# A change to a kernel

A Trainium2 kernel in raw Bass. Each change is traced through the code before it is run; then its result is given, and at the end why.

## The inputs

From the reference program:

~~~python
kernel_name = 'mk_sandwich_d2_jaxref_r8_c45b1c'
~~~

The reference program's inputs, by name, type and shape:

~~~text
L0_attn_X: float32 [2, 1024, 256]
L0_attn_Wq: float32 [256, 256]
L0_attn_bq: float32 [256]
L0_attn_Wk: float32 [256, 256]
L0_attn_bk: float32 [256]
L0_attn_Wv: float32 [256, 256]
L0_attn_bv: float32 [256]
L0_attn_Wo: float32 [256, 256]
L0_attn_bo: float32 [256]
L0_ffn_w_gate: int8 [256, 1024]
L0_ffn_w_up: int8 [256, 1024]
L0_ffn_w_down: int8 [1024, 256]
L0_ffn_s_gate: float32 [1024]
L0_ffn_s_up: float32 [1024]
L0_ffn_s_down: float32 [256]
L1_attn_W: float32 [256, 768]
L1_attn_b: float32 [768]
L1_ffn_w1: float32 [1024, 256]
L1_ffn_b1: float32 [1024]
L1_ffn_w2: float32 [256, 1024]
L1_ffn_b2: float32 [256]
~~~

## The kernel

This version passes the check below. Parts that the changes do not touch are left out, as marked.

~~~python
from contextlib import ExitStack
import numpy as np
from concourse import mybir
F32 = mybir.dt.float32
F16 = mybir.dt.float16
BF16 = mybir.dt.bfloat16
I8 = mybir.dt.int8
ALU = mybir.AluOpType
ACT = mybir.ActivationFunctionType
AX_X = mybir.AxisListType.X
P = 128
HEADS = 16
QUAD = 4
BANK = 512
EPS = 1e-5
QUANT_EPS = 1e-8
XS = 16.0
WS = 64.0
QS = 16.0
# ... lines 20 to 23 left out
    def __init__(self, sem, step=1):
        self.sem, self.step, self.count, self.value = sem, step, 0, {}
# ... lines 26 to 28 left out
def sandwich(nc, x_in, wq, wk, wv, wo, bqk, bv, bo, wg, wu, wd, sg, su, sd, w2, b2qkv, w1t, b1, w2t, b2, out):
    B, S, D = x_in.shape
    TOK = B * S
    NT = TOK // P
    CH = BANK
    TC = CH // P
    NC = TOK // CH
    CB = S // CH
    KC = D // P
    DH = D // HEADS
    INTER = 4 * wg.shape[1]
    FB = INTER // P
    NQ = HEADS // QUAD
    NQUADS = B * NQ
    KT = S // P
    NST = 3
    assert D == KC * P and DH * 8 == P and QUAD * 32 == P and CB == 2 and NC == 4
    whole = ExitStack()
    with whole:
        def sem(name):
            return whole.enter_context(nc.semaphore(name))
        def sb(stack, name, shape, dt):
            return stack.enter_context(nc.sbuf_tensor(name, shape, dt))
        def pb(stack, name, shape, dt):
# ... lines 53 to 61 stand in the diff
        wg16 = sb(whole, "wg16", [P, KC, INTER], F16)
        wu16 = sb(whole, "wu16", [P, KC, INTER], F16)
        wd16 = sb(whole, "wd16", [P, FB, D], F16)
        w1_16 = sb(whole, "w1_16", [P, KC, INTER], F16)
        w2_16 = sb(whole, "w2_16", [P, FB, D], F16)
        wl_hi = sb(whole, "wl_hi", [P, KC, 3 * D], F16)
        wl_lo = sb(whole, "wl_lo", [P, KC, 3 * D], F16)
        sg_sb = sb(whole, "sg_sb", [P, FB], F32)
        su_sb = sb(whole, "su_sb", [P, FB], F32)
        b1_sb = sb(whole, "b1_sb", [P, FB], F32)
# ... lines 72 to 77 stand in the diff
        y = sb(whole, "y", [P, TC, D], F32)
        t32 = y[:].rearrange("p i d -> p (i d)").rearrange("p (a c) -> p a c", a=2)
        stats_o = sb(whole, "stats_o", [P, TC, 6], F32)
        stats_x = sb(whole, "stats_x", [P, TC, 6], F32)
        mv_o = sb(whole, "mv_o", [P, TC, 2], F32)
        rstd_o = sb(whole, "rstd_o", [P, TC], F32)
        mv_x = sb(whole, "mv_x", [P, TC, 2], F32)
        rstd_x = sb(whole, "rstd_x", [P, TC], F32)
        scratch = nc.dram_tensor("qk_scratch", [HEADS, 4 * DH, TOK], F16, kind="Internal")
        den_scr = nc.dram_tensor("den_scratch", [NQUADS, QUAD, S], F32, kind="Internal")
        rec_scr = nc.dram_tensor("rec_scratch", [NQUADS, QUAD, S], F32, kind="Internal")
        x_loaded = [sem(f"x_loaded{c}") for c in range(NC)]
        qkv_w_loaded = sem("qkv_w_loaded")
        bqk_loaded = sem("bqk_loaded")
        wl_loaded = sem("wl_loaded")
# ... lines 93 to 98 stand in the diff
        pool_step = sem("pool_step")
        act_step = sem("act_step")
        v_ones = sem("v_ones")
        add3_made = sem("add3_made")
# ... lines 103 to 106 left out
        qk_stored = [[sem(f"qk_stored{c}_{m}") for m in range(D // P)] for c in range(NC)]
        steps = {"dve": 0, "pool": 0, "act": 0}
        step_sem = {"dve": dve_step, "pool": pool_step, "act": act_step}
        def then(engine, name, instruction):
            steps[name] += 1
            instruction.then_inc(step_sem[name], 1)
            engine.wait_ge(step_sem[name], steps[name])
        def ln_rows(dve, mv, stats, tiles):
            for i, t in enumerate(tiles):
                last = nc.vector.bn_stats(stats[:, i, :], t)
            then(dve, "dve", last)
            for i in range(len(tiles)):
                last = nc.vector.bn_aggr(mv[:, i, :], stats[:, i, :])
            return last
        life = ExitStack()
        VW = DH + 1
        assert (NQUADS - 1) % NST == 1
        LOADS = (((0, slice(0, 2 * DH)), (2 * DH, slice(0, DH))),
                 ((0, slice(2 * DH, 3 * DH)), (DH, slice(2 * DH, 4 * DH))))
        QK_ROWS, ROWS = 3 * DH, 3 * DH + 2
        HALF = P // 2
        stacks_of = {i: (sb(life, f"q_st{i}", [P, 2, S], F16), sb(life, f"k_st{i}", [P, 2, S], F16)) for i in (0, 2, 1)}
        q_st, k_st = ([stacks_of[i][n] for i in range(NST)] for n in range(2))
        v_aug = sb(life, "v_aug", [P, NT, HEADS * VW + 32 - VW], F32)
        behind = sb(life, "behind", [P, 4, P + HALF], BF16)
        pick = sb(life, "pick", [P, P + HALF], BF16)
        parts = sb(life, "parts", [P, 2, QUAD, KT, 4], F32)
# ... lines 134 to 139 stand in the diff
        b2_b = sb(life, "b2_b", [P, D], F32)
        wlf = sb(life, "wlf", [P, KC, 3 * D], F32)
        ps = pb(whole, "ps", [P, 8, BANK], F32)
        ph = ExitStack()
        w0_hi = sb(ph, "w0_hi", [P, KC, 3 * D], F16)
        w0_lo = sb(ph, "w0_lo", [P, KC, 3 * D], F16)
        w0f = attn[:, 0, 0:KC * 3 * D].rearrange("p (k n) -> p k n", k=KC)
        i8_words = attn[:, 0, 0:3 * 512].bitcast(mybir.dt.int32).rearrange("p (w n) -> p w n", w=3)
        i8 = i8_words.bitcast(I8)
        assert TOK == KC * INTER
        bqk_sb = sb(ph, "bqk_sb", [P, 4], F32)
        bqk16 = sb(ph, "bqk16", [P, 4], F32)
        bv_b = sb(ph, "bv_b", [P, D], F32)
# ... lines 153 to 157 left out
        xt_hi0 = sb(ph, "xt_hi0", [P, 2, KC, CH], F16)
        xt_lo0 = sb(ph, "xt_lo0", [P, 2, KC, CH], F16)
        qk16 = sb(ph, "qk16", [P, 2, 4, KC, CH], F16)
        ps_t = ps[:, 0:KC, :]
# ... lines 162 to 188 left out
        QC, NPROBS = CH // 2, 6
        CQ = S // QC
        probs = sb(ph, "probs", [P, NPROBS, QUAD, QC], F32)
# ... lines 192 to 197 left out
        KINDS = [([(t, 0, 4)], (slice(t, t + 1), 0)) for t in range(TC, KT)]
        KINDS += [([(t, 0, 2), (t + TC, TC, 2)], (slice(t, KT, TC), 1)) for t in (3, 2)]
        KINDS += [([(t, t // 2 * 2 if t < TC else TC + (t - TC) // 2 * 2, 1) for t in (1, 3, 5, 7)], (slice(1, KT, 2), 2))]
        KINDS += [([(t, t, 1) for t in range(TC * d, TC * (d + 1))], (slice(TC * d, TC * (d + 1)), 3)) for d in range(2)]
# ... lines 202 to 207 left out
        DIAGS = [u for u, (c, j) in enumerate(UNITS) if j >= QC // P * c]
        ENDS = [u for u, (c, j) in enumerate(UNITS) if c % 2 and j == QC // P * (c + 1) - 1]
        JOBS = [("q", 2, 3), ("v", 2, 1), ("q", 3, 0), ("q", 3, 1), ("v", 3, 0), ("q", 3, 2), ("q", 3, 3), ("v", 3, 1)]
        PIECES_AT = {job: (4 * n + 4, 4 * n + 6) for n, job in enumerate(JOBS)}
        ROUND = "PVPSSVPSPSVPVPSSVPVSPSVSPVSPVVSPSVPSVSPVSPVSPVVSSPVPVSPVVS"
# ... lines 213 to 218 stand in the diff
        max_made = sem("max_made")
        max_read = sem("max_read")
        max_full = sem("max_full")
        max_turned = sem("max_turned")
# ... lines 223 to 226 left out
        exp_done = sem("exp_done")
        masked = sem("masked")
# ... lines 229 to 236 left out
        attn_in = [sem(f"attn_in{i}") for i in range(2)]
# ... lines 238 to 247 left out
        life.close()
        ph = whole
        NH, NA = 6, 4
        xt_hi = sb(ph, "xt_hi2", [P, 2, KC, CH], F16)
        xt_lo = sb(ph, "xt_lo2", [P, 2, KC, CH], F16)
        h_lo = sb(ph, "h_lo", [P, 2, FB, CH], F16)
        h_hi = sb(ph, "h_hi", [P, 2, FB, CH], F16)
        act_out = sb(ph, "act_out", [P, NA, CH], F32)
        h32 = sb(ph, "h32", [P, NH, CH], F32)
        qt = sb(ph, "qt", [P, KC, TOK], F32)
        kt32 = sb(ph, "kt32", [P, 2, CH], F32)
        sums = sb(ph, "sums", [P, 4, KC, NC], F32)
        tot = sb(ph, "tot", [P, B, 4, KC], F32)
        y_l = sb(ph, "y_l", [P, TC, D], F32)
# ... lines 262 to 264 left out
        sq_junk = sb(ph, "sq_junk", [P, CH], BF16)
        kv_junk = sb(ph, "kv_junk", [P, CH], BF16)
        ps_slot = [ps[:, 4 + 2 * i:6 + 2 * i, :].rearrange("p a n -> p (a n)") for i in range(2)]
        ps_blk = [ps[:, 2 * i:2 * i + 2, :] for i in range(2)]
        ORDER = []
# ... lines 270 to 277 stand in the diff
                "DOWN1:2.3 LOW2:0 DOWN1:3.0 DOWN1:3.1 SCALE1:2 STAT1:2 ADD1:2 LNN2:1 LNS2:2 SCALE1:3 DOWN1:3.2 STAT1:3 "
                "QKV:0.0 LOW2:1 DOWN1:3.3 TURN2:1 KV:0 QKV:0.1 QKV:0.2 QKV:1.0 LNN2:2 ADD1:3 QKV:1.1 QKV:1.2 TURN2:2 "
                "LNS2:3 QKV:2.0 BACK:0 TURN2:3 KV:1 QKV:2.1 LOW2:2 LNN2:3 FACTOR:0 QKV:2.2 STAT2:0 LOW2:3 QKV:3.0 ADD2:0 "
                "KV:2 LNS3:0 STAT2:1 BACK:1 LNN3:0 ADD2:1 QKV:3.1 QKV:3.2 KV:3 LOW3:0 FACTOR:1 TURN3:0 LNS3:1 UP:0.0 "
                "STAT2:2 BACK:2 UP:0.1 UP:0.2 LNN3:1 ADD2:2 LNS3:2 LOW3:1 TURN3:1 UP:0.3 BACK:3 STAT2:3 UP:1.0 LNN3:2 "
                "UP:1.1 ADD2:3 UP:1.2 LNS3:3 TURN3:2 UP:1.3 DOWN3:0.0 DOWN3:0.1 DOWN3:0.2 LOW3:2 LNN3:3 STAT3:0 UP:2.0 "
                "DOWN3:0.3 UP:2.1 TURN3:3 ADD3:0 UP:2.2 UP:2.3 DOWN3:1.0 DOWN3:1.1 DOWN3:1.2 UP:3.0 DOWN3:1.3 UP:3.1 "
                "LOW3:3 DOWN3:2.0 STAT3:1 UP:3.2 UP:3.3 DOWN3:2.1 ADD3:1 DOWN3:2.2 DOWN3:2.3 DOWN3:3.0 STAT3:2 DOWN3:3.1 "
                "DOWN3:3.2 STAT3:3.0 DOWN3:3.3 ADD3:2 STAT3:3.1 STAT3:3.2 ADD3:3.0 ADD3:3.1 ADD3:3.2 ").split():
            kind, at = word.split(":")
# ... lines 288 to 294 stand in the diff
        TILED = ("WO", "DOWN1", "DOWN3")
        slot_use = {s[0:2]: n for n, s in enumerate(s for s in ORDER if s[0] in SLOTTED and s[2:] in ((), (0,)))}
        filled = {s[0:2]: n + 1 for n, s in enumerate(
            s for s in ORDER if s[0] in SLOTTED and s[2:] == ((TC - 1,) if s[0] in TILED else ()))}
        NPAIR = {"GU": FB, "QKV": 3, "UP": FB // 2}
        BLOCKED = [s for s in ORDER if s[0] in NPAIR]
        pair_use = {s: n for n, s in enumerate(BLOCKED)}
        def numbered(*kinds):
            return {s: n for n, s in enumerate(s for s in ORDER if s[0].rstrip("0123") in kinds)}
        PARTS = (slice(0, 2), slice(2, 3), slice(3, 4))
        outs, lns, turns = numbered("STAT"), numbered("LNN"), numbered("TURN")
        adds = {("STAT" + s[0][-1], *s[1:]): n + 1 for s, n in numbered("ADD").items()}
        def part_of(s):
            return slice(0, TC) if len(s) == 2 else PARTS[s[2]]
        LATE_ADDS = [s for s in ORDER if s[0] == "ADD3" and s[1] >= NC // 2]
        scaled = {("STAT3", *s[1:]): n + 1 for n, s in enumerate(LATE_ADDS)}
# ... lines 311 to 314 left out
        HIDDEN = [(s[0], s[1], f) for s in BLOCKED if s[0] != "QKV"
                  for f in ((s[2],) if s[0] == "GU" else (2 * s[2], 2 * s[2] + 1))]
        hidden = {key: m for m, key in enumerate(HIDDEN)}
        hiddens = {s: n for n, s in enumerate(dict.fromkeys(key[0:2] for key in HIDDEN))}
        BEFORE = {"LNS1": "STAT0", "LNS2": "STAT1", "LNS3": "STAT2", "GU": "TURN1", "QKV": "TURN2", "UP": "TURN3",
                  "STAT0": "WO", "STAT1": "DOWN1", "STAT2": "BACK", "STAT3": "DOWN3", "DOWN1": "GU", "DOWN3": "UP"}
# ... lines 321 to 324 left out
        for s in ORDER:
            if s[0] in ("ADD0", "ADD2"):
                freed[(BEFORE["STAT" + s[0][-1]], *s[1:])] = x_final, adds[("STAT" + s[0][-1], *s[1:])]
            elif s[0] == "SCALE1" or s[0] == "ADD3" and s not in LATE_ADDS or s[0].startswith("LOW"):
                last_reads += 1
                source = "TURN" + s[0][-1] if s[0].startswith("LOW") else BEFORE["STAT" + s[0][-1]]
# ... lines 331 to 349 left out
        def high_half(engine, m):
            n = hiddens[HIDDEN[m][0:2]]
            engine.wait_ge(h32_done, m + 1)
            if n >= 2 and HIDDEN[m][2] == 0:
                engine.wait_ge(slot_made, down_made[n - 2])
            nc.scalar.activation(h_hi[:, n % 2, HIDDEN[m][2], :], h32[:, m % NH, :], ACT.Copy).then_inc(hi_done, 1)
        slot_made = sem("slot_made")
        pair_made = sem("pair_made")
        out_stats = sem("out_stats")
        out_rstd = sem("out_rstd")
# ... lines 360 to 396 left out
        with nc.Block() as block:
            @block.sync
            def _(sp):
                def stacks(i, *which):
# ... lines 401 to 409 left out
                    rows = scratch[g * QUAD:(g + 1) * QUAD, :, b * S:(b + 1) * S].rearrange("(p f) r t -> f r p t", f=2)
# ... lines 411 to 421 left out
                def store_den(i):
                    sp.wait_ge(o_copied, CB * (i + 1))
                    sp.dma_start(den_scr[i], o_sb[DH:P:32, i % 2, :]).then_inc(den_out, 16)
# ... lines 425 to 436 left out
                def gather(i):
                    sp.wait_ge(attn_done, i + 1)
                    b, g = divmod(i, NQ)
                    for h in range(QUAD):
                        k, row = divmod((QUAD * g + h) * DH, P)
                        sp.dma_start(attn[row:row + DH, k, b * S:(b + 1) * S], o_sb[32 * h:32 * h + DH, i % 2, :])\
                            .then_inc(attn_in[i % 2], 16)
# ... lines 444 to 446 left out
                def store_qk(c, blocks):
                    for u in blocks:
                        m = u // 2
                        heads = scratch[m * P // DH:(m + 1) * P // DH, :, c * CH:(c + 1) * CH]
                        for a, made in ((2 * (u % 2), qk_hi), (2 * (u % 2) + 1, qk_lo)):
                            sp.wait_ge(made, 4 * c + u + 1)
                            sp.dma_start(heads[:, a * DH:(a + 1) * DH, :], qk16[:, c % 2, a, m, :]).then_inc(qk_stored[c][m], 16)
# ... lines 454 to 459 left out
                for dst, src in ((sg_sb, sg), (su_sb, su), (b1_sb, b1), (bl_sb, b2qkv)):
                    sp.dma_start(dst[:], src).then_inc(small_loaded, 16)
                for dst, src in ((sd_b, sd), (b2_b, b2)):
                    sp.dma_start(dst[:], src.partition_broadcast(P)).then_inc(small_loaded, 16)
                sp.dma_start(wo_sb[:], wo.rearrange("(k p) n -> p k n", p=P)).then_inc(wo_loaded, 16)
# ... lines 465 to 498 left out
                for s in ORDER:
                    if s[0] == "ADD3":
                        n += 1
                        sp.wait_ge(x_final, adds[("STAT3", *s[1:])])
                        tiles = slice(TC * s[1] + part_of(s).start, TC * s[1] + part_of(s).stop)
                        dst = out.rearrange("b (n p) d -> p (b n) d", p=P)[:, tiles, :]
                        sp.dma_start(dst, x[:, tiles, :]).then_inc(stored, 16)
                sp.wait_ge(stored, 16 * n)
            @block.tensor
            def _(pe):
                def take_slot(s):
                    n = slot_use[s[0:2]]
                    if n == 0:
                        pe.wait_ge(max_out, NQUADS)
                        pe.wait_ge(max_read, NQUADS * MAXES)
                    elif n == 3:
                        pe.wait_ge(o_copied, CB * NQUADS)
# ... lines 516 to 518 left out
                def take_pair(key):
                    if pair_use[key] >= 2:
                        pe.wait_ge(*pair_freed[pair_use[key] - 2])
                    elif pair_use[key] == 0:
                        pe.wait_ge(exp_done, NU * NQUADS)
                    return pair_of(key)
                def blocks(s, halves):
                    par = turns[(BEFORE[s[0]], s[1])] % 2
                    ps = take_pair(s)
                    for i, (terms, col) in enumerate(halves):
                        cols = slice(col * P, (col + 1) * P)
                        jobs = [(w, r, k) for k in range(KC) for w, r in terms]
                        for j, (w, r, k) in enumerate(jobs):
                            last = nc.tensor.matmul(ps[:, i, :], w[:, k, cols], r[:, par, k, :],
                                                    start=j == 0, stop=j == len(jobs) - 1)
                    last.then_inc(pair_made, 1)
# ... lines 535 to 551 stand in the diff
                    kind, c = s[0:2]
                    if kind == "WO":
                        project(s)
                    elif kind.startswith("TURN"):
                        ps = take_slot(s)
                        pe.wait_ge(xn_ready, turns[s] + 1)
                        for i in range(TC):
                            for k in range(KC):
                                last = nc.tensor.transpose(ps[:, k * CH + i * P:k * CH + (i + 1) * P],
                                                           xn[:, turns[s] % 2, i, k * P:(k + 1) * P], ident[:])
                        last.then_inc(slot_made, 1)
                    elif kind in ("GU", "UP", "QKV"):
# ... lines 564 to 566 left out
                        if kind == "GU":
                            blocks(s, [([(w, xt_hi), (w, xt_lo)], f) for w in (wg16, wu16)])
                        elif kind == "UP":
# ... lines 570 to 572 left out
                    elif kind in ("DOWN1", "DOWN3"):
                        n, w = hiddens[(BEFORE[kind], c)], wd16 if kind == "DOWN1" else w2_16
# ... lines 575 to 579 left out
                        to = tile_of((kind, c), i)
                        if kind == "DOWN3":
                            nc.tensor.matmul(to, add3[:], bias3[:, 1, :], start=True, stop=False)
                        for f in range(FB):
                            for h in (h_hi, h_lo):
                                last = nc.tensor.matmul(to, h[:, n % 2, f, i * P:(i + 1) * P], w[:, f, :],
                                                        start=kind == "DOWN1" and f == 0 and h is h_hi,
# ... lines 587 to 589 left out
                        if i == TC - 1:
                            last.then_inc(slot_made, 1)
                    elif kind == "BACK":
# ... lines 593 to 598 left out
                        last.then_inc(slot_made, 1)
                def masks(out, half):
                    rows = slice(half * HALF, (half + 1) * HALF)
# ... lines 602 to 605 left out
                def piece_pair(i, n):
# ... lines 607 to 624 left out
                    for t, first, count in blocks:
                        for half in range(2):
                            rows = slice(half * HALF, half * HALF + QK_ROWS)
# ... lines 628 to 643 left out
                def scores(i, u):
# ... lines 645 to 655 left out
                    to = scores_at(u, n % 2)
                    for pair in range(2):
                        for h in range(2):
                            rows = slice(h * HALF, h * HALF + ROWS)
# ... lines 660 to 662 left out
                def product(i, u):
# ... lines 664 to 667 left out
                    if n == 0:
                        pe.wait_ge(v_ones, 2)
                        pe.wait_ge(wsum_done, 1)
                    if u in DIAGS:
                        pe.wait_ge(masked, i * len(DIAGS) + DIAGS.index(u) + 1)
                    if j == 0 and c % 2 == 0 and n:
                        pe.wait_ge(o_copied, i * CB + c // 2)
# ... lines 675 to 703 left out
                def make_qk(c, u, between=0):
# ... lines 705 to 712 left out
                    terms = [(w, r, k) for k in range(KC) for w, r in ((w0_hi, hi), (w0_hi, lo), (w0_lo, hi))]
# ... lines 714 to 718 left out
                def make_v(c, half, between=0):
                    if 2 * c + half:
                        pe.wait_ge(v_done, 2 * c + half)
                    hi, lo = xt_hi0[:, c % 2], xt_lo0[:, c % 2]
                    for i in range(2):
                        if i:
                            pieces(between)
                        rows = slice((2 * half + i) * P, (2 * half + i + 1) * P)
                        terms = [(r, w, k) for k in range(KC) for r, w in ((hi, w0_hi), (hi, w0_lo), (lo, w0_hi))]
# ... lines 728 to 752 left out
                def multiply(n):
# ... lines 754 to 756 left out
                    elif n == EARLY_TURN - LAG:
                        stage(FIRST[-2])
                for i in range(NQUADS):
                    at = {"S": 0, "P": 0, "V": -LAG}
                    for step in ROUND:
                        if step == "S":
                            scores(i, at[step])
                        elif step == "P":
                            pieces(issued[0] + 2)
                        elif i or at[step] >= 0:
                            multiply(i * NU + at[step])
                        at[step] += 1
                for n in range(NQUADS * NU - LAG, NQUADS * NU):
                    multiply(n)
                for s in LATE:
                    stage(s)
            @block.scalar
            def _(act):
# ... lines 775 to 781 stand in the diff
                            act.wait_ge(pair_made, before + 1)
                        nc.scalar.activation(xt_hi[:, turns[s] % 2].rearrange("p k n -> p (k n)"), slot_of(s),
                                             ACT.Copy).then_inc(turn_hi, 1)
                    elif kind == "GU":
                        f, m = s[2], hidden[s]
                        if m == 0:
                            act.wait_ge(pv_done, NU * NQUADS)
# ... lines 789 to 792 left out
                        nc.scalar.activation(act_out[:, m % NA, :], pair_of(s)[:, 0, :], ACT.Silu,
                                             scale=sg_sb[:, f:f + 1]).then_inc(silu_done, 1)
                    elif kind == "UP":
                        act.wait_ge(pair_made, pair_use[s] + 1)
                        for f in (2 * s[2], 2 * s[2] + 1):
# ... lines 798 to 800 left out
                            nc.scalar.activation(h32[:, m % NH, :], src, ACT.Gelu,
                                                 bias=b1_sb[:, f:f + 1], scale=1.0 / XS).then_inc(h32_done, 1)
                            if f == 0:
                                act.wait_ge(slot_made, down_made[n - 2])
                            nc.scalar.activation(h_hi[:, n % 2, f, :], src, ACT.Gelu,
                                                 bias=b1_sb[:, f:f + 1], scale=1.0 / XS).then_inc(hi_done, 1)
                    elif kind == "QKV" and s[2] < 2:
                        f = s[2]
                        act.wait_ge(pair_made, pair_use[s] + 1)
                        for i in range(2):
                            bias = bl_sb[:, 2 * f + i:2 * f + i + 1]
                            src = pair_of(s)[:, i, :]
                            if f == 0:
                                nc.scalar.activation(qt[:, i, c * CH:(c + 1) * CH], src, ACT.Identity, bias=bias, scale=sc)
# ... lines 815 to 823 left out
                    elif s in LATE_ADDS:
                        stat = ("STAT3", *s[1:])
                        rstd = moments(s)[2]
                        act.wait_ge(out_rstd, outs[stat] + 1)
                        if len(s) == 2:
                            act.wait_ge(x_final, adds[("STAT3", c - 1)])
                        for i in range(part_of(s).start, part_of(s).stop):
                            last = nc.scalar.activation(scaled_in(s)[:, i, :], tile_of(("DOWN3", c), i), ACT.Copy,
                                                        scale=rstd[:, i:i + 1])
# ... lines 833 to 836 left out
                def scale_max(i):
# ... lines 838 to 840 left out
                    nc.scalar.activation(max_scaled[:], ps_m[0:QUAD * KT, max_slot(i, MAXES), 0:P], ACT.Copy,
                                         scale=-1.0 / (QS * QS)).then_inc(max_out, 1)
                def copy_out(n):
                    i, c = divmod(n, CB)
                    act.wait_ge(pv_done, i * NU + ENDS[c] + 1)
                    if i >= 2 and c == 0:
                        act.wait_ge(attn_in[i % 2], 16 * QUAD * (i // 2))
                    nc.scalar.activation(o_sb[:, i % 2, c * CH:(c + 1) * CH], ps_o, ACT.Copy).then_inc(o_copied, 1)
                for n, w in enumerate((wq, wk, wv)):
                    act.dma_start(w0f[:, :, n * D:(n + 1) * D], w.rearrange("(k p) n -> p k n", p=P)).then_inc(qkv_w_loaded, 16)
# ... lines 851 to 853 left out
                nc.scalar.activation(w0_hi[:], w0f, ACT.Copy, scale=WS).then_inc(w0_hi_done, 1)
                def high(c):
# ... lines 856 to 859 left out
                    nc.scalar.activation(xt_hi0[:, c % 2], ps_t, ACT.Copy).then_inc(xt_hi_done, 1)
                def weight_sum(i):
                    act.wait_ge(tern_loaded, 32)
                    then(act, "act", nc.scalar.activation(below[:], w12f[:, i, :], ACT.Abs, accum_out=wsum[:, i:i + 1]))
                def widen(n, dst):
                    act.wait_ge(i8_loaded, 48)
                    nc.scalar.activation(dst[:].rearrange("p a b -> p (a b)"), i8[:, n, :], ACT.Copy).then_inc(i8_cast, 1)
                high(0)
                act.wait_ge(bq_done, 1)
                for c in range(NC):
                    for u in range(4):
# ... lines 871 to 874 left out
                        nc.scalar.activation(t32[:, n % 2, :], ps_q[u % 2], ACT.Identity,
                                             bias=bqk16[:, 2 * a + m:2 * a + m + 1], scale=QS / (XS * WS)).then_inc(qk_t32, 1)
# ... lines 877 to 879 left out
                        nc.scalar.activation(qk16[:, c % 2, 2 * a, m, :], t32[:, n % 2, :], ACT.Copy).then_inc(qk_hi, 1)
# ... lines 881 to 884 left out
                        elif (c, u) == (2, 3):
                            weight_sum(1)
                        elif (c, u) == (3, 0):
                            act.wait_ge(wl_loaded, 16)
                            nc.scalar.activation(wl_hi[:], wlf[:], ACT.Copy, scale=WS).then_inc(wl_hi_done, 1)
                        elif (c, u) == (3, 1):
                            widen(0, wg16)
                        elif (c, u) == (3, 2):
                            widen(1, wu16)
                widen(2, wd16)
                act.wait_ge(wsum_all, 1)
                nc.scalar.activation(thr[:, 0, :], ps_w, ACT.Copy, scale=1.0 / (D * INTER)).then_inc(wsum_done, 1)
# ... lines 897 to 908 stand in the diff
                            act.wait_ge(pv_done, n - NPROBS + 1)
                        act.wait_ge(scores_made, n + 1)
                        nc.scalar.activation(probs[:, n % NPROBS].rearrange("p (a h) n -> p a h n", a=2)[:, :, :, 0:w],
                                             scores_at(u, n % 2), ACT.Exp, scale=0.25 / (QS * QS)).then_inc(exp_done, 1)
                        if n == EARLY_TURN:
# ... lines 914 to 917 left out
                copy_out(copied)
                act.wait_ge(scales_made, 3)
                nc.scalar.activation(table[:], sg_sb[:, 0:1], ACT.Silu)
                for s in LATE:
# ... lines 922 to 929 stand in the diff
                        last = nc.gpsimd.tensor_scalar(dst, dst, scale, None, ALU.mult)
                    last.then_inc(done, 1)
                def stage(s):
                    kind, c = s[0:2]
                    if kind == "NORM":
                        normalise(NQUADS - 1)
                    elif kind.startswith("STAT"):
# ... lines 937 to 943 stand in the diff
                            then(pool, "pool", nc.gpsimd.tensor_tensor(owes[:, part], mv[:, part, 0], dst[:, part], ALU.mult))
                            nc.gpsimd.tensor_tensor(owed[:, tiles], owed[:, tiles], owes[:, part], ALU.add).then_inc(owed_done, 1)
                            pool.wait_ge(owed_done, 3 * NC + scaled[s] if s in scaled else outs[s] + 1)
                    elif kind.startswith("LNS"):
                        pool.wait_ge(x_stats, lns[("LNN" + kind[-1], c)] + 1)
                        rstd(mv_x[:, :, 1], rstd_x[:], XS, x_rstd)
                    elif kind == "FACTOR":
                        b = c
                        pool.wait_ge(q_done, 4 * CB * (b + 1))
                        pool.wait_ge(k_done, 2 * CB * (b + 1))
                        t = tot[:, b]
                        then(pool, "pool", nc.gpsimd.tensor_tensor(t[:, 0:3], sums[:, 0:3, :, CB * b], sums[:, 0:3, :, CB * b + 1],
                                                                   ALU.add))
                        half = minus_half[:, 0:2 * KC].rearrange("p (a k) -> p a k", a=2)
                        then(pool, "pool", nc.gpsimd.tensor_tensor(t[:, 0:2], t[:, 0:2], half, ALU.pow))
                        then(pool, "pool", nc.gpsimd.tensor_tensor(t[:, 2], t[:, 2], bl_sb[:, 2 * KC:3 * KC], ALU.mult))
                        then(pool, "pool", nc.gpsimd.tensor_tensor(t[:, 1], t[:, 1], t[:, 0], ALU.mult))
                        pool.wait_ge(kv_done, 2 * CB * (b + 1))
                        then(pool, "pool", nc.gpsimd.tensor_tensor(t[:, 3], sums[:, 3, :, CB * b], sums[:, 3, :, CB * b + 1], ALU.add))
                        then(pool, "pool", nc.gpsimd.tensor_tensor(t[:, 3], t[:, 3], t[:, 2], ALU.add))
                        nc.gpsimd.tensor_tensor(t[:, 3], t[:, 3], t[:, 1], ALU.mult).then_inc(factor_done, 1)
                    for m in LOW.get(s, ()):
                        n, f = hiddens[HIDDEN[m][0:2]], HIDDEN[m][2]
                        pool.wait_ge(hi_done, m + 1)
                        if n >= 2 and f == 0:
                            pool.wait_ge(slot_made, down_made[n - 2])
                        nc.gpsimd.tensor_tensor(h_lo[:, n % 2, f, :], h32[:, m % NH, :], h_hi[:, n % 2, f, :],
                                                ALU.subtract).then_inc(lo_done, 1)
                def normalise(i):
                    pool.wait_ge(rec_in[i % 2], 16 * QUAD * (i // 2 + 1))
                    pool.wait_ge(o_copied, CB * (i + 1))
                    nc.gpsimd.tensor_tensor(o_sb[:, i % 2, :], o_sb[:, i % 2, :], rec_b[:, i % 2, :], ALU.mult).then_inc(attn_done, 1)
                then(pool, "pool", nc.gpsimd.memset(ident[:], 0.0))
# ... lines 977 to 982 left out
                then(pool, "pool", nc.gpsimd.memset(add3[:], 0.0))
                for n in range(3):
                    nc.gpsimd.memset(add3[32 * n:32 * n + 1, :], 1.0).then_inc(add3_made, 1)
# ... lines 986 to 988 left out
                def rstd_of(c):
# ... lines 990 to 993 left out
                    then(pool, "pool", nc.gpsimd.tensor_scalar(r, mv0[:, c % 2, :, 1], EPS, None, ALU.add))
                    then(pool, "pool", nc.gpsimd.tensor_tensor(r, r, minus_half[:, 0:TC], ALU.pow))
                    nc.gpsimd.tensor_scalar(r, r, XS, None, ALU.mult).then_inc(rstd_done, 1)
# ... lines 997 to 1000 left out
                then(pool, "pool", nc.gpsimd.memset(behind[:], 0.0))
                nc.gpsimd.affine_select(out=behind[:], in_=behind[:], compare_op=ALU.is_ge, fill=-BIG, base=0,
                                        pattern=[[0, 4], [-1, P + HALF]], channel_multiplier=1).then_inc(masks_made, 1)
                then(pool, "pool", nc.gpsimd.memset(pick[:], 0.0))
                for half in range(2):
# ... lines 1006 to 1012 stand in the diff
                    then(pool, "pool", nc.gpsimd.tensor_copy(bias3[:, n, :], b[:]))
                    then(pool, "pool", nc.gpsimd.tensor_tensor(rest[:, n, :], b[:], bias3[:, n, :], ALU.subtract))
                    then(pool, "pool", nc.gpsimd.tensor_copy(bias3[32:64, n, :], rest[32:64, n, :]))
                    then(pool, "pool", nc.gpsimd.tensor_copy(bias3[64:96, n, :], rest[64:96, n, :]))
                    then(pool, "pool", nc.gpsimd.tensor_tensor(rest[64:96, n, :], rest[64:96, n, :], bias3[64:96, n, :],
                                                               ALU.subtract))
                    nc.gpsimd.tensor_copy(bias3[64:96, n, :], rest[64:96, n, :]).then_inc(bias_made, 1)
# ... lines 1020 to 1022 left out
                for c in range(NC):
                    for u in range(4):
# ... lines 1025 to 1028 left out
                        nc.gpsimd.tensor_tensor(qk16[:, c % 2, 2 * a + 1, m, :], t32[:, n % 2, :], qk16[:, c % 2, 2 * a, m, :],
                                                ALU.subtract).then_inc(qk_lo, 1)
                        if (c, u) == (2, 3):
                            pool.wait_ge(small_loaded, 112)
                            nc.gpsimd.tensor_scalar(sg_sb[:], sg_sb[:], 1.0 / XS, None, ALU.mult).then_inc(scales_made, 1)
                            nc.gpsimd.tensor_scalar(su_sb[:], su_sb[:], FS / XS, None, ALU.mult).then_inc(scales_made, 1)
                            nc.gpsimd.tensor_scalar(sd_b[:], sd_b[:], 1.0 / FS, None, ALU.mult).then_inc(scales_made, 1)
                        elif (c, u) == (3, 0):
                            pool.wait_ge(act_step, 2)
                            bias_parts(0, bo_b)
                        elif (c, u) == (3, 2):
                            bias_parts(1, b2_b)
                pool.wait_ge(wsum_done, 1)
                then(pool, "pool", nc.gpsimd.tensor_scalar(thr[:, 0, :], thr[:, 0, :], QUANT_EPS, None, ALU.max))
                then(pool, "pool", nc.gpsimd.tensor_scalar(thr[:, 1, :], thr[:, 0, :], -0.5, None, ALU.mult))
                nc.gpsimd.tensor_scalar(thr[:, 0, :], thr[:, 0, :], 0.5, None, ALU.mult).then_inc(thr_made, 1)
                def split_max(i):
# ... lines 1046 to 1049 left out
                    then(pool, "pool", nc.gpsimd.tensor_copy(hi, max_scaled[:]))
                    nc.gpsimd.tensor_tensor(lo, max_scaled[:], hi, ALU.subtract).then_inc(max_split, 1)
                    pool.wait_ge(max_split, i + 1)
                split_max(0)
                for i in range(NQUADS):
                    for k, u in enumerate(DIAGS):
                        n = i * NU + u
                        if i == 0 and k == TC:
# ... lines 1058 to 1063 stand in the diff
                            for s in FIRST:
                                stage(s)
                        pool.wait_ge(exp_done, n + 1)
                        tri = probs[:, n % NPROBS, :, 0:P]
                        nc.gpsimd.affine_select(out=tri, in_=tri, compare_op=ALU.is_ge, fill=0.0, base=0,
                                                pattern=[[0, QUAD], [1, P]], channel_multiplier=-1).then_inc(masked, 1)
# ... lines 1070 to 1073 left out
            @block.vector
            def _(dve):
                def stage(s):
                    kind, c = s[0:2]
# ... lines 1078 to 1083 stand in the diff
                        dve.wait_ge(x_final, sum(t[0].startswith("ADD") for t in ORDER[:ORDER.index(s)]))
                        row = sd_b[:].unsqueeze(1).broadcast_to([P, TC, D])
                        nc.vector.tensor_tensor(y[:], slot_of(source).rearrange("p (i d) -> p i d", d=D), row,
                                                ALU.mult).then_inc(slot_free, 1)
                    elif kind.startswith("STAT"):
                        source = (BEFORE[kind], c)
                        part = part_of(s)
                        stats, mv, _ = moments(s)
                        if len(s) == 3 and s[2] + 1 < len(PARTS):
                            dve.wait_ge(part_made, s[2] + 1)
                        else:
                            dve.wait_ge(slot_made, filled[source])
# ... lines 1096 to 1098 left out
                        src = [tile_of(source, i) for i in range(part.start, part.stop)]
                        if kind == "STAT1":
                            dve.wait_ge(*freed[source])
                            src = [y[:, i, :] for i in range(TC)]
                        ln_rows(dve, mv[:, part], stats[:, part], src)\
                            .then_inc(out_stats, 1)
                    elif kind.startswith("ADD"):
                        stat = ("STAT" + kind[-1], *s[1:])
                        source = (BEFORE[stat[0]], *s[1:])
                        part = part_of(s)
                        src = y if kind == "ADD1" else slot_of(source[0:2]).rearrange("p (i d) -> p i d", d=D)
                        dve.wait_ge(out_rstd, outs[stat] + 1)
                        dve.wait_ge(out_stats, outs[stat] + 1)
                        if kind == "ADD3":
# ... lines 1113 to 1115 left out
                            else:
                                for i in range(TC):
                                    last = nc.vector.tensor_scalar(y[:, i, :], src[:, i, :], mv_o[:, i, 0:1], rstd_o[:, i:i + 1],
                                                                   ALU.subtract, ALU.mult)
# ... lines 1120 to 1136 left out
                    elif kind.startswith("LNN"):
                        dve.wait_ge(x_rstd, lns[s] + 1)
                        dve.wait_ge(x_stats, lns[s] + 1)
                        if lns[s] >= 2:
                            dve.wait_ge(slot_made, xn_turned[lns[s] - 2])
# ... lines 1142 to 1145 left out
                    elif kind.startswith("LOW"):
# ... lines 1147 to 1149 left out
                        nc.vector.tensor_tensor(xt_lo[:, par].rearrange("p k n -> p (k n)"), slot_of(turn),
                                                xt_hi[:, par].rearrange("p k n -> p (k n)"), ALU.subtract).then_inc(slot_free, 1)
                    elif kind == "KV":
                        v_blocks = ("QKV", c, 2)
                        dve.wait_ge(pair_made, pair_use[v_blocks] + 1)
                        for i in range(2):
# ... lines 1156 to 1158 left out
                            nc.vector.tensor_tensor_reduce(kv_junk[:], pair_of(v_blocks)[:, i, :], kt32[:, i, :], 1.0 / (XS * WS), 0.0,
                                                           ALU.mult, ALU.add, sums[:, 3, i, c:c + 1]).then_inc(kv_done, 1)
# ... lines 1161 to 1167 left out
                    for m in GATED.get(s, ()):
                        f = HIDDEN[m][2]
                        if m == 0:
                            dve.wait_ge(pv_done, NU * NQUADS)
# ... lines 1172 to 1174 left out
                        nc.vector.scalar_tensor_tensor(h32[:, m % NH, :], pair_of(HIDDEN[m])[:, 1, :], su_sb[:, f:f + 1],
                                                       act_out[:, m % NA, :], ALU.mult, ALU.mult).then_inc(h32_done, 1)
                def maxima(i, n):
# ... lines 1178 to 1182 left out
                    dst = parts[:, i % 2, h, tiles, slot]
                    src = ps_m[:, max_slot(i, n), :].rearrange("p (a k) -> p a k", a=dst.shape[1])
                    nc.vector.tensor_reduce(dst, src, axis=AX_X, op=ALU.max).then_inc(max_read, 1)
# ... lines 1186 to 1218 left out
                def low(c):
# ... lines 1220 to 1223 left out
                    nc.vector.tensor_tensor(xt_lo0[:, c % 2], ps_t, xt_hi0[:, c % 2], ALU.subtract).then_inc(xt_lo_done, 1)
                def copy_v(c, half):
                    dve.wait_ge(v_made, 2 * c + half + 1)
# ... lines 1227 to 1238 left out
                nc.vector.scalar_tensor_tensor(w0_lo[:].rearrange("p a b -> p (a b)"), w0f.rearrange("p a b -> p (a b)"),
                                               WS, w0_hi[:].rearrange("p a b -> p (a b)"),
                                               ALU.mult, ALU.subtract).then_inc(w0_done, 1)
                low(0)
                dve.wait_ge(bqk_loaded, 32)
                nc.vector.tensor_scalar(bqk16[:], bqk_sb[:], QS, None, ALU.mult).then_inc(bq_done, 1)
# ... lines 1245 to 1304 left out
~~~

## The check

Each version is built for the chip and then run in the instruction-level simulator with its race detector on. The run must end, and the outputs must be finite and agree with the reference within bounds. A version can fail by a data race, a semaphore race, a deadlock, NaN or inf, wrong values, a read of memory that it has not written, or a refusal by the build. The simulator fills memory that was never written with NaN and refuses most reads of bytes that still belong to an earlier tile. The race detector takes semaphore waits and drains, with what follows from them, as order. Queue order serves between TensorE's matmuls and transposes, except in the row-tile case below; on another engine it does not order a compute instruction's write after an earlier compute instruction's read, whatever the distance. It also counts as data races, when nothing orders them, two engines on one PSUM bank and 32-partition quadrant, reads included; two matmuls from different row tiles of one tiling mode into one bank and quadrant; and two Pool instructions in which different Q7 cores both read or both write the same 16 partitions, the cores being counted from each operand's start partition. A wait on an engine's compute instruction covers its earlier compute instructions. Most reads of SBUF or PSUM bytes last written under another tensor's name are refused, padding included.

## Change 1, to the kernel above

~~~diff
--- before.py
+++ after.py
@@ -53,9 +53,11 @@
             return stack.enter_context(nc.psum_tensor(name, shape, dt))
         x = sb(whole, "x", [P, NT, D], F32)
         ident = sb(whole, "ident", [P, P], F32)
-        wo_sb = sb(whole, "wo_sb", [P, KC, D], F32)
+        wo_hi = sb(whole, "wo_hi", [P, KC, D], F16)
+        wo_lo = sb(whole, "wo_lo", [P, KC, D], F16)
         bias3 = sb(whole, "bias3", [P, 2, D], BF16)
         add3 = sb(whole, "add3", [P, P], BF16)
+        add3_o = sb(whole, "add3_o", [P, P], BF16)
         owed = sb(whole, "owed", [P, NT], F32)
         table = sb(whole, "table", [P, 1], F32)
         owes = sb(whole, "owes", [P, TC], F32)
@@ -72,6 +74,8 @@
         bl_sb = sb(whole, "bl_sb", [P, 3 * KC], F32)
         sd_b = sb(whole, "sd_b", [P, D], F32)
         attn = sb(whole, "attn", [P, KC, TOK], F32)
+        attn_hi = sb(whole, "attn_hi", [P, 2, KC, CH], F16)
+        attn_lo = sb(whole, "attn_lo", [P, 2, KC, CH], F16)
         thr = sb(whole, "thr", [P, 2, 2], F32)
         minus_half = sb(whole, "minus_half", [P, 8], F32)
         xn = sb(whole, "xn", [P, 2, TC, D], F32)
@@ -93,6 +97,11 @@
         i8_loaded = sem("i8_loaded")
         tern_loaded = sem("tern_loaded")
         wo_loaded = sem("wo_loaded")
+        wo_hi_made = sem("wo_hi_made")
+        wo_lo_made = sem("wo_lo_made")
+        add3_o_made = sem("add3_o_made")
+        attn_high = sem("attn_high")
+        attn_split = sem("attn_split")
         small_loaded = sem("small_loaded")
         consts = sem("consts")
         dve_step = sem("dve_step")
@@ -134,6 +143,7 @@
         rowmax = sb(life, "rowmax", [P, 2, QUAD, KT], F32)
         max_scaled = sb(life, "max_scaled", [QUAD * KT, P], F32)
         max_hl = sb(life, "max_hl", [QUAD * KT, 2, 2, P], F16)
+        wo_sb = sb(life, "wo_sb", [P, KC, D], F32)
         w12f = sb(life, "w12f", [P, 2, KC * INTER], F32)
         below = sb(life, "below", [P, KC * INTER], F16)
         bo_b = sb(life, "bo_b", [P, D], F32)
@@ -213,6 +223,7 @@
         assert [ROUND.count(kind) for kind in "SPV"] == [NU, len(PAIRS), NU]
         LEAD = 6
         LAG = 4
+        HIGH_AT, LOW_AT, WO_AT = (6, 13), (4, 6), 8
         MAX_AT = 16
         SPLIT_AT = min(u for u in DIAGS if u >= MAX_AT)
         stacks_in = [sem(f"stacks_in{i}") for i in range(NST)]
@@ -270,8 +281,8 @@
         for word in (
                 "WO:0.0 WO:0.1 WO:0.2 WO:0.3 STAT0:0 ADD0:0 LNS1:0 LNN1:0 TURN1:0 LOW1:0 GU:0.0 GU:0.1 WO:1.0 WO:1.1 "
                 "RECIP:7 GU:0.2 WO:1.2 STAT0:1 WO:1.3 GU:0.3 NORM:7 GU:0.4 ADD0:1 LNS1:1 GU:0.5 GU:0.6 GU:0.7 TURN1:1 "
-                "WO:2.0 LNN1:1 LOW1:1 WO:2.1 WO:2.2 GU:1.0 GU:1.1 WO:2.3 GU:1.2 DOWN1:0.0 STAT0:2 DOWN1:0.1 DOWN1:0.2 "
-                "DOWN1:0.3 WO:3.0 ADD0:2 LNS1:2 GU:1.3 SCALE1:0 LNN1:2 STAT1:0 GU:1.4 ADD1:0 WO:3.1 WO:3.2 GU:1.5 STAT0:3 "
+                "HALF:2 WO:2.0 LNN1:1 LOW1:1 WO:2.1 WO:2.2 GU:1.0 GU:1.1 WO:2.3 GU:1.2 DOWN1:0.0 STAT0:2 DOWN1:0.1 DOWN1:0.2 "
+                "DOWN1:0.3 HALF:3 WO:3.0 ADD0:2 LNS1:2 GU:1.3 SCALE1:0 LNN1:2 STAT1:0 GU:1.4 ADD1:0 WO:3.1 WO:3.2 GU:1.5 STAT0:3 "
                 "WO:3.3 TURN1:2 GU:1.6 LOW1:2 GU:1.7 GU:2.0 GU:2.1 GU:2.2 ADD0:3 GU:2.3 DOWN1:1.0 DOWN1:1.1 GU:2.4 LNS1:3 "
                 "LNN1:3 DOWN1:1.2 GU:2.5 LNS2:0 TURN1:3 GU:2.6 GU:2.7 LOW1:3 DOWN1:1.3 GU:3.0 SCALE1:1 LNN2:0 STAT1:1 "
                 "GU:3.1 GU:3.2 TURN2:0 ADD1:1 GU:3.3 GU:3.4 GU:3.5 DOWN1:2.0 GU:3.6 LNS2:1 DOWN1:2.1 GU:3.7 DOWN1:2.2 "
@@ -288,7 +299,7 @@
             ORDER.append((kind, *(int(n) for n in at.split("."))))
         LAST = NU * (NQUADS - 1)
         EARLY_TILE = {LAST - LAG + i: i for i in range(TC)}
-        EARLY_TURN = LAST + 16
+        EARLY_TURN = LAST + 17
         FIRST, LATE = ORDER[:TC + 6], ORDER[TC + 6:]
         assert FIRST[0][0] == "WO" and FIRST[-2][0] == "TURN1"
         SLOTTED = ("WO", "TURN1", "DOWN1", "TURN2", "BACK", "TURN3", "DOWN3")
@@ -535,17 +546,19 @@
                 def project(s):
                     c, i = s[1:3]
                     if i == 0:
+                        pe.wait_ge(add3_o_made, 3)
                         pe.wait_ge(add3_made, 3)
                         pe.wait_ge(bias_made, 2)
-                        pe.wait_ge(wo_loaded, 16)
-                        for arrived in attn_in:
-                            pe.wait_ge(arrived, 16 * QUAD * (NQ // 2) * (c // CB + 1))
+                        pe.wait_ge(wo_hi_made, 1)
+                        pe.wait_ge(wo_lo_made, 1)
+                        pe.wait_ge(attn_split, c + 1)
                         take_slot(s)
-                    rows = slice((TC * c + i) * P, (TC * c + i + 1) * P)
+                    rows = slice(i * P, (i + 1) * P)
                     to = slot_of(s)[:, i * D:(i + 1) * D]
-                    nc.tensor.matmul(to, add3[:], bias3[:, 0, :], start=True, stop=False)
-                    for k in range(KC):
-                        last = nc.tensor.matmul(to, attn[:, k, rows], wo_sb[:, k, :], start=False, stop=k == KC - 1)
+                    nc.tensor.matmul(to, add3_o[:], bias3[:, 0, :], start=True, stop=False)
+                    terms = [(half, w, k) for k in range(KC) for half, w in ((attn_hi, wo_hi), (attn_hi, wo_lo), (attn_lo, wo_hi))]
+                    for j, (half, w, k) in enumerate(terms):
+                        last = nc.tensor.matmul(to, half[:, c % 2, k, rows], w[:, k, :], start=False, stop=j == len(terms) - 1)
                     if i == TC - 1:
                         last.then_inc(slot_made, 1)
                 def stage(s):
@@ -775,7 +788,9 @@
                 sc = 1.0 / (XS * WS)
                 def stage(s):
                     kind, c = s[0:2]
-                    if kind.startswith("TURN"):
+                    if kind == "HALF":
+                        high_out(c)
+                    elif kind.startswith("TURN"):
                         act.wait_ge(slot_made, filled[s])
                         if turns[s] >= 2:
                             before = max(n for b, n in pair_use.items() if turns[(BEFORE[b[0]], b[1])] == turns[s] - 2)
@@ -897,12 +912,23 @@
                 for c in range(2, NC):
                     for m in range(KC):
                         act.wait_ge(qk_stored[c][m], 16 * 4)
+                def high_out(c):
+                    for arrived in attn_in:
+                        act.wait_ge(arrived, 16 * QUAD * (NQ // 2) * (c // CB + 1))
+                    if c >= 2:
+                        act.wait_ge(slot_made, filled[("WO", c - 2)])
+                    nc.scalar.activation(attn_hi[:, c % 2], attn[:, :, c * CH:(c + 1) * CH], ACT.Copy).then_inc(attn_high, 1)
                 copied = 0
                 scale_max(0)
                 for i in range(NQUADS):
                     for u in range(NU):
                         n = i * NU + u
                         first, w = width(u)
+                        if i == NQUADS - 2 and u in HIGH_AT:
+                            high_out(HIGH_AT.index(u))
+                        if u == WO_AT and i == 0:
+                            act.wait_ge(wo_loaded, 16)
+                            nc.scalar.activation(wo_hi[:], wo_sb[:], ACT.Copy, scale=WS).then_inc(wo_hi_made, 1)
                         if u == MAX_AT and i + 1 < NQUADS:
                             scale_max(i + 1)
                         if n >= NPROBS:
@@ -922,8 +948,8 @@
                     stage(s)
             @block.gpsimd
             def _(pool):
-                def rstd(var, dst, scale, done):
-                    then(pool, "pool", nc.gpsimd.tensor_scalar(dst, var, EPS, None, ALU.add))
+                def rstd(var, dst, scale, done, eps=EPS):
+                    then(pool, "pool", nc.gpsimd.tensor_scalar(dst, var, eps, None, ALU.add))
                     last = nc.gpsimd.tensor_tensor(dst, dst, minus_half[:, 0:dst.shape[1]], ALU.pow)
                     if scale != 1.0:
                         then(pool, "pool", last)
@@ -937,7 +963,7 @@
                         _, mv, dst = moments(s)
                         part = part_of(s)
                         pool.wait_ge(out_stats, outs[s] + 1)
-                        rstd(mv[:, part, 1], dst[:, part], 1.0, out_rstd)
+                        rstd(mv[:, part, 1], dst[:, part], 1.0, out_rstd, EPS * (XS * WS) ** 2 if kind == "STAT0" else EPS)
                         if kind != "STAT3" or s in scaled:
                             pool.wait_ge(out_rstd, outs[s] + 1)
                             tiles = slice(TC * c + part.start, TC * c + part.stop)
@@ -1006,7 +1032,7 @@
                     rows = slice(half * HALF, (half + 1) * HALF)
                     nc.gpsimd.tensor_copy(pick[rows, HALF:P], ident[rows, rows]).then_inc(masks_made, 1)
                     pool.wait_ge(masks_made, 3 + half)
-                nc.gpsimd.memset(v_aug[:, :, 0:HEADS * VW].rearrange("p n (h e) -> p n h e", e=VW)[:, :, :, DH], 1.0).then_inc(v_ones, 1)
+                nc.gpsimd.memset(v_aug[:, :, 0:HEADS * VW].rearrange("p n (h e) -> p n h e", e=VW)[:, :, :, DH], 1.0 / XS).then_inc(v_ones, 1)
                 nc.gpsimd.memset(v_aug[:, :, HEADS * VW:], 1.0).then_inc(v_ones, 1)
                 def bias_parts(n, b):
                     rest = below[:, 0:4 * D].bitcast(F32).rearrange("p (n d) -> p n d", n=2)
@@ -1058,6 +1084,19 @@
                             pool.wait_ge(wl_hi_done, 1)
                             then(pool, "pool", nc.gpsimd.tensor_scalar(wlf[:], wlf[:], WS, None, ALU.mult))
                             nc.gpsimd.tensor_tensor(wl_lo[:], wlf[:], wl_hi[:], ALU.subtract).then_inc(wl_lo_done, 1)
+                        if i == 0 and k == TC + 2:
+                            pool.wait_ge(wo_hi_made, 1)
+                            then(pool, "pool", nc.gpsimd.tensor_scalar(wo_sb[:], wo_sb[:], WS, None, ALU.mult))
+                            nc.gpsimd.tensor_tensor(wo_lo[:], wo_sb[:], wo_hi[:], ALU.subtract).then_inc(wo_lo_made, 1)
+                            then(pool, "pool", nc.gpsimd.memset(add3_o[:], 0.0))
+                            for n in range(3):
+                                nc.gpsimd.memset(add3_o[32 * n:32 * n + 1, :], XS * WS).then_inc(add3_o_made, 1)
+                                pool.wait_ge(add3_o_made, n + 1)
+                        if i == NQUADS - 2 and k in LOW_AT:
+                            c = LOW_AT.index(k)
+                            pool.wait_ge(attn_high, c + 1)
+                            nc.gpsimd.tensor_tensor(attn_lo[:, c], attn[:, :, c * CH:(c + 1) * CH], attn_hi[:, c],
+                                                    ALU.subtract).then_inc(attn_split, 1)
                         if u == SPLIT_AT and i + 1 < NQUADS:
                             split_max(i + 1)
                         if i == NQUADS - 1 and k == TC:
@@ -1078,6 +1117,11 @@
                     tiles = range(TC * c, TC * (c + 1))
                     if kind == "RECIP":
                         reciprocals(NQUADS - 1)
+                    elif kind == "HALF":
+                        dve.wait_ge(attn_high, c + 1)
+                        dve.wait_ge(attn_split, c)
+                        nc.vector.tensor_tensor(attn_lo[:, c % 2], attn[:, :, c * CH:(c + 1) * CH], attn_hi[:, c % 2],
+                                                ALU.subtract).then_inc(attn_split, 1)
                     elif kind == "SCALE1":
                         source = ("DOWN1", c)
                         dve.wait_ge(slot_made, filled[source])
~~~

### Trace

1. Hunks in order.
- 53: `wo_sb` leaves `whole`; `wo_hi`, `wo_lo` (F16) and `add3_o` (BF16) are added.
- 72: `attn_hi`, `attn_lo`, F16, two chunk slots each.
- 93: semaphores `wo_hi_made`, `wo_lo_made`, `add3_o_made`, `attn_high`, `attn_split`.
- 134: `wo_sb` re-enters in `life`.
- 213: `HIGH_AT, LOW_AT, WO_AT = (6, 13), (4, 6), 8`.
- 270: words `HALF:2` and `HALF:3` go into the order string.
- 288: `EARLY_TURN` moves from `LAST + 16` to `LAST + 17`.
- 535: `project` uses three F16 products and waits on the new semaphores.
- 775 and 897: ACT gets `high_out` and the `wo_hi` cast.
- 922 and 937: `rstd` takes an eps; STAT0 scales it.
- 1006: the v ones column becomes `1.0 / XS`.
- 1058: Pool makes `wo_lo`, `add3_o`, and `attn_lo` for chunks 0 and 1.
- 1078: DVE makes `attn_lo` for chunks 2 and 3 at HALF.

2. Sizes. DH = 16, so D = 256, KC = 2; CH = 512, CB = 2, NC = 4, B = 2, so S = 1024, TOK = 2048, TC = 4, KT = 8. `TOK == KC * INTER` gives INTER = 1024, FB = 8. NQ = 4, NQUADS = 8. The permanent growth is 8 KiB for the attn halves, 2 KiB for the wo halves, 256 B for `add3_o`, less 2 KiB for `wo_sb`. The total cannot be formed because allocations are left out.

3. Is the scaling consistent? A ones column of 1/16 makes the denominator 1/16 of the sum, so the normalised output carries 16 = XS. `wo_hi + wo_lo` carries 64 = WS. The bias rows hold `XS * WS` = 1024, exact in BF16. The projection is therefore 1024 times larger, and LayerNorm with `EPS * (XS * WS) ** 2` cancels it. The mean used by STAT0 and the rstd used by ADD0 are of the scaled rows, so they match. Values agree.

4. Is `wo_hi`/`wo_lo` ordered? ACT at quad 0, u = 8 waits `wo_loaded` 16, casts, increments `wo_hi_made`. Pool waits `wo_hi_made` 1 before it scales `wo_sb` in place, so the write follows ACT's read; `then` separates the scale from the subtract. PE waits both. `add3_o` gets its zero memset through `then`, then three rows at 0, 32, 64, each waited. PE waits 3. Closed by `pe.wait_ge(add3_o_made, 3)`.

5. Chunks 0 and 1. ACT at quad 6 waits both `attn_in` at 16 * 4 * 2 = 128. `copy_out` for quads 4 and 5 already waits `16 * QUAD * (i // 2)` = 128 on each, so no later gather's increment can stand in for an earlier one. ACT increments `attn_high` to 1, then 2. The printed construction puts DIAGS at units such as 0, 1, 4, 5, 10, 11, 18, 19, if the left-out UNITS list runs in c, j order; then Pool's k = 4 is u = 10, after ACT's u = 6, and k = 6 is u = 18, after ACT's u = 13. Pool's subtracts raise `attn_split` to 1 and 2. No cycle shows here.

6. Slot reuse for chunks 2 and 3. ACT waits `filled[("WO", c - 2)]`. The fills run WO:0.3, TURN1:0, WO:1.3, TURN1:1, giving 1, 2, 3, 4. PE's WO:0 waited `attn_split` 1, so Pool's reads of `attn_hi` also precede ACT's overwrite. DVE's write of `attn_lo[:, 0]` follows `attn_high` 3, which follows WO:0's last matmul. Both overwrites are ordered. `attn_split` passes from Pool to DVE through `dve.wait_ge(attn_split, c)`, so the increments are ordered as well.

7. Does the HALF:2 position leave every queue able to advance? The order now reads `... ADD0:1 LNS1:1 GU:0.5 GU:0.6 GU:0.7 TURN1:1` and then `HALF:2 WO:2.0 LNN1:1 LOW1:1`. HALF:2 runs on two engines: ACT (`high_out(c)`) and DVE (the subtract). FIRST is `ORDER[:10]`, ending at LOW1:0, so all these words are in LATE.

ACT, running `for s in LATE`, meets TURN1:1 first: `act.wait_ge(slot_made, filled[s])`, that is `slot_made >= 4`. Only after that comes HALF:2, which raises `attn_high` from 2 to 3.

PE's TURN1:1 is the fill that brings `slot_made` to 4. It first executes `pe.wait_ge(xn_ready, turns[s] + 1)`; `turns` of TURN1:1 is 1, so it needs `xn_ready >= 2`.

8. Who raises `xn_ready` to 2? The LNN branch on DVE is the stage that normalises into `xn` (`x_rstd`, `x_stats`, and the `xn_turned` wait guard its slots); the line with the increment itself is left out, in 1142-1145. LNN1:0 gives 1 and LNN1:1 gives 2, as TURN n is paired with LNN n by the numbering. So PE's TURN1:1 waits for DVE's LNN1:1.

9. What stands before LNN1:1 on DVE? In ORDER, HALF:2 does: `dve.wait_ge(attn_high, c + 1)` with c = 2 asks for 3. DVE cannot issue LNN1:1 until that wait is met. The DVE loop over LATE is among the left-out lines 1245-1304; DVE's `stage` has the same per-word form and the new branch, and the order list is one list for all engines.

10. Can anything else bring `attn_high` to 3? The only increment is in `high_out`. Its calls are the two at quad 6, for chunks 0 and 1, and the one in ACT's HALF stage. So 3 comes only from ACT's HALF:2, behind ACT's TURN1:1.

The cycle is: ACT TURN1:1 waits PE TURN1:1 (`slot_made` 4); PE TURN1:1 waits DVE LNN1:1 (`xn_ready` 2); DVE LNN1:1 is queued behind DVE HALF:2 (`attn_high` 3); ACT HALF:2 is queued behind ACT TURN1:1. Could `slot_made` reach 4 otherwise? WO:2's fill comes after TURN1:1 on PE, and it needs `attn_split` 3 from DVE's HALF:2. It cannot.

11. Did the order before the change have this cycle? There TURN1:1 also precedes LNN1:1, but nothing DVE runs between ADD0:1 and LNN1:1 waits on ACT's TURN1:1, so DVE simply reaches LNN1:1. The inversion was harmless until a two-engine word was put between them.

12. HALF:3 for comparison: it follows LOW1:1 and DOWN1:0.3, and the neighbouring TURN1:2 and LNN1:2 both come after it. ACT needs `slot_made` 3 there, long met. No second cycle.

13. `EARLY_TURN` at `LAST + 17` shifts PE's TURN1:0 and ACT's counterpart together; their surrounding lines are partly left out. Of the TURN words only TURN1:0 is issued early (`stage(FIRST[-2])`), so TURN1:1 is not rescued.

14. Weighing: scaling, slot reuse and the new casts hold on the printed lines. The cycle at HALF:2 does not depend on timing, and it precedes any output. The remaining doubts are the left-out DVE loop and the unformed space total. The forecast is a deadlock.

Verdict before the run: it deadlocks (chance of passing: 6 in 100).

### Result

The version failed with a data race.

~~~text
RaceCondition: Single-core race (core 0)
READ(probs) without proper synchronization with prior op WRITE(probs) which is Pool instruction #90, but this READ is only synchronized with Pool instructions through #81.
Prior Instruction I-6126 :  PL TensorScalarAffineSelect wait:S[exp_done]>=3 out=[dt.float32@probs_set+2048:[[6144, 128], [256, 4], [1, 128]]] in=[R[Pool_zero], dt.float32@probs_set+2048:[[6144, 128], [256, 4], [1, 128]]] base=0 pattern=[[0, 4], [1, 128]] channel_multiplier=-1 compare_op=AluOpType.is_ge fill_value=nan  update:S[masked]++1
Current Instruction I-1122 :  PE Matmult wait:S[exp_done]>=15 out=[dt.float32@ps_set+3840:[[4096, 32], [1, 256]]] in=[dt.float32@probs_set+2048:[[6144, 128], [1, 256]], dt.float32@v_aug_set+574:[[4592, 128], [1, 32]]] start_tensor_calc=False stop_tensor_calc=False tile_size=(128, 32) tile_position=(0, 0) 
~~~

## Trying a fix

The Pool write waits for `exp_done` 3 and starts at element 2048 of `probs`: n = 2, slot 2. The PE read waits for 15: n = 14, also slot 2. Change 1's `for n in range(3):` overwrites the mask loop's `n = i * NU + u` at i = 0, k = 6 and leaves 2. The likely n = 18 mask therefore hits slot 2. Six new instructions, two of `split_max` and this mask make the nine from #81 to #90; PE has waited only for the sixth mask. The inner loop gets its own name. No other printed insertion clobbers a live name. Steps 7 to 10 also hold on the likely DVE loop: HALF:2 must follow LNN1:1, without moving a compute word.

~~~diff
--- before.py
+++ after.py
@@ -282,5 +282,5 @@
                 "WO:0.0 WO:0.1 WO:0.2 WO:0.3 STAT0:0 ADD0:0 LNS1:0 LNN1:0 TURN1:0 LOW1:0 GU:0.0 GU:0.1 WO:1.0 WO:1.1 "
                 "RECIP:7 GU:0.2 WO:1.2 STAT0:1 WO:1.3 GU:0.3 NORM:7 GU:0.4 ADD0:1 LNS1:1 GU:0.5 GU:0.6 GU:0.7 TURN1:1 "
-                "HALF:2 WO:2.0 LNN1:1 LOW1:1 WO:2.1 WO:2.2 GU:1.0 GU:1.1 WO:2.3 GU:1.2 DOWN1:0.0 STAT0:2 DOWN1:0.1 DOWN1:0.2 "
+                "WO:2.0 LNN1:1 HALF:2 LOW1:1 WO:2.1 WO:2.2 GU:1.0 GU:1.1 WO:2.3 GU:1.2 DOWN1:0.0 STAT0:2 DOWN1:0.1 DOWN1:0.2 "
                 "DOWN1:0.3 HALF:3 WO:3.0 ADD0:2 LNS1:2 GU:1.3 SCALE1:0 LNN1:2 STAT1:0 GU:1.4 ADD1:0 WO:3.1 WO:3.2 GU:1.5 STAT0:3 "
                 "WO:3.3 TURN1:2 GU:1.6 LOW1:2 GU:1.7 GU:2.0 GU:2.1 GU:2.2 ADD0:3 GU:2.3 DOWN1:1.0 DOWN1:1.1 GU:2.4 LNS1:3 "
@@ -1090,7 +1090,7 @@
                             nc.gpsimd.tensor_tensor(wo_lo[:], wo_sb[:], wo_hi[:], ALU.subtract).then_inc(wo_lo_made, 1)
                             then(pool, "pool", nc.gpsimd.memset(add3_o[:], 0.0))
-                            for n in range(3):
-                                nc.gpsimd.memset(add3_o[32 * n:32 * n + 1, :], XS * WS).then_inc(add3_o_made, 1)
-                                pool.wait_ge(add3_o_made, n + 1)
+                            for term in range(3):
+                                nc.gpsimd.memset(add3_o[32 * term:32 * term + 1, :], XS * WS).then_inc(add3_o_made, 1)
+                                pool.wait_ge(add3_o_made, term + 1)
                         if i == NQUADS - 2 and k in LOW_AT:
                             c = LOW_AT.index(k)
~~~

The mask keeps n = 18, so it waits for `exp_done` 19 and writes slot 0, and the wrong write to slot 2 is gone. With HALF:2 behind LNN1:1, DVE can raise `xn_ready` before it waits for `attn_high` 3; PE's WO:2.0 still waits for `attn_split` 3. The risk is in the left-out tables such as `GATED`, which may depend on word positions, and in late stages that the failed run never reached. A pass is more likely than not. Chance of passing: 73 in 100.

The patched version passed the check.

The pass, not repeated on a chip, confirms both hunks together; neither was run alone, so the cycle at HALF:2 and its cure remain unproven. The rename cures the race and adds no wait. The forecast's "n = 18", the count to #90 and the DVE order rest on left-out lines. "without moving a compute word" is false: HALF:2 itself computes, in `high_out` and DVE's subtract.

## Why change 1 failed

The rule is Python's scoping: a `for` statement opens no scope, so an inner loop's variable stays bound in the enclosing body. The lines after the loop build their waits and slot indices from whatever it holds. Before the change, no printed line between `n = i * NU + u` and the mask rebound it. A chip would be harmed too: the code emits a mask on the wrong tile and none on the intended one, while `masked` still counts up.

The second rule, on which the move of HALF:2 rests, comes from the code: each engine runs its words in order, so a wait that another engine can meet only after a later word of the same queue is never met.

The trace in hindsight. Step 4 is right about the orders it checks but missed the fault. It closed on the semaphores and did not carry the added loop's variable into the mask lines below it. Step 5 is not touched by this: it is about quad 6, where `n = i * NU + u` has set n afresh.

Step 14 forecast a deadlock from the cycle at HALF:2, yet the fault acts in quad 0, long before LATE. The cycle itself (steps 7 to 10) follows from the printed order if LNN1:1 raises `xn_ready` to 2 and DVE runs LATE in that order, both on left-out lines; the failing run stopped at the race and did not test it. The patched version does not have it: `LNN1:1 HALF:2 LOW1:1` puts DVE's LNN1:1 before the wait on `attn_high`.

To carry over. When lines are inserted into a Python function that emits a kernel, check each name they bind, loop variables included, against the later lines that read it before it is bound again, and carry the new value into their waits and slot indices.
